# A change to a kernel

A Trainium2 kernel in Tile. Each change is traced through the code before it is run; then its result is given, and at the end why.

## The inputs

From the reference program:

~~~python
kernel_name = 'mk_decoder_preln_d1_seqx_r8_d90bc3'
~~~

The reference program's inputs, by name, type and shape:

~~~text
x: float32 [64, 64, 128]
ctx_1024: float32 [64, 64, 128]
L0_attn_W_DQ: float32 [128, 32]
L0_attn_b_DQ: float32 [32]
L0_attn_W_UQ: float32 [32, 1024]
L0_attn_b_UQ: float32 [1024]
L0_attn_W_DKV: float32 [128, 32]
L0_attn_b_DKV: float32 [32]
L0_attn_W_UK: float32 [32, 1024]
L0_attn_b_UK: float32 [1024]
L0_attn_W_UV: float32 [32, 1024]
L0_attn_b_UV: float32 [1024]
L0_attn_W_QR: float32 [32, 256]
L0_attn_b_QR: float32 [256]
L0_attn_W_KR: float32 [128, 32]
L0_attn_b_KR: float32 [32]
L0_attn_W_O: float32 [1024, 128]
L0_attn_b_O: float32 [128]
L0_xattn_Wg: float32 [128, 8]
L0_xattn_bg: float32 [8]
L0_xattn_W1: float32 [8, 128, 512]
L0_xattn_b1: float32 [8, 512]
L0_xattn_W2: float32 [8, 512, 128]
L0_xattn_b2: float32 [8, 128]
L0_ffn_gate_w: float32 [32, 128]
L0_ffn_gate_bias: float32 [32]
L0_ffn_w_gate: float32 [32, 64, 128]
L0_ffn_w_up: float32 [32, 64, 128]
L0_ffn_w_down: float32 [32, 128, 64]
L0_ffn_sh_gate: float32 [128, 128]
L0_ffn_sh_up: float32 [128, 128]
L0_ffn_sh_down: float32 [128, 128]
~~~

## The kernel

This version passes the check below. Parts that the changes do not touch are left out, as marked.

~~~python
import math
from contextlib import ExitStack
import concourse.bass as bass
import concourse.tile as tile
from concourse import mybir
from concourse.masks import make_identity
from concourse._compat import with_exitstack
F32 = mybir.dt.float32
F32R = mybir.dt.float32r
BF16 = mybir.dt.bfloat16
I32 = mybir.dt.int32
U32 = mybir.dt.uint32
DRAM = bass.MemoryType.DRAM
AF = mybir.ActivationFunctionType
ALU = mybir.AluOpType
AX = mybir.AxisListType
PSUM = bass.MemoryType.PSUM
P = 128
D = 128
B, S = 64, 64
TOK = B * S
TB = 512
NBLK = TOK // TB
NB = TB // S
NT = TB // P
NTT = TOK // P
H = 8
NQ = H // 2
DC = 32
DK = DC + 1
KA = DC + 2 * DK
HG = 3
NG = (H + HG - 1) // HG
EX = 8
TOPK = 2
XT = 512
XC = XT // P
NX = (TOPK * TOK + EX * (XT - 1)) // XT
FC = 4
ER = 32
NCH = ER // 2
GR = 8
EPS = 1e-5
NEVER = -3.0e38
@with_exitstack
def decoder_kernel(ctx: ExitStack, tc: tile.TileContext, a: dict, out: bass.AP):
    nc = tc.nc
    wp = ctx.enter_context(tc.tile_pool(name="weights", bufs=1))
    sm = ctx.enter_context(tc.tile_pool(name="small", bufs=1))
    dram = ctx.enter_context(tc.tile_pool(name="dram", bufs=1, space=DRAM))
    def load(pool, name, shape, src=None, eng=None):
        t = pool.tile(shape, F32, tag=name, name=name)
        (eng or nc.sync).dma_start(out=t, in_=a[name] if src is None else src)
        return t
    def in_tiles(ap, blk):
        return ap[blk * TB : (blk + 1) * TB, :].rearrange("(n p) d -> p n d", p=P)
    xs = wp.tile([P, NTT, D], F32, tag="xs", name="xs")
    def xblk(blk):
        return xs[:, blk * NT : (blk + 1) * NT, :]
    nc.sync.dma_start(out=xblk(0), in_=in_tiles(a["x"], 0))
    ident = wp.tile([P, P], F32, tag="ident", name="ident")
    make_identity(nc, ident)
    neg_half = wp.tile([P, NT], F32, tag="neg_half", name="neg_half")
    nc.gpsimd.memset(neg_half, -0.5)
    def per_row(ap, shape):
        return ap.unsqueeze(ap.ndim).to_broadcast(shape)
    def pair(pool, name, shape):
        return [pool.tile(shape, F32R, tag=name + x, name=name + x) for x in "hl"]
    def split(hi, lo, src, hi_eng=None, lo_eng=None):
        if hi_eng is nc.vector:
            nc.vector.tensor_copy(hi, src)
        else:
            nc.scalar.copy(hi, src)
        (lo_eng or nc.vector).tensor_tensor(lo, src, hi, ALU.subtract)
    def mm3(out, w, x, start, stop):
        nc.tensor.matmul(out, lhsT=w[0], rhs=x[0], start=start, stop=False)
        nc.tensor.matmul(out, lhsT=w[0], rhs=x[1], start=False, stop=False)
        nc.tensor.matmul(out, lhsT=w[1], rhs=x[0], start=False, stop=stop)
    def moments(x):
        nt = x.shape[1]
        stats = sm.tile([P, NT, 6], F32, tag="stats", name="stats", bufs=2)
        mv = sm.tile([P, NT, 2], F32, tag="mv", name="mv", bufs=3)
        for n in range(nt):
            nc.vector.bn_stats(stats[:, n, :], x[:, n, :])
            nc.vector.bn_aggr(mv[:, n, :], stats[:, n, :])
        ve = sm.tile([P, NT], F32, tag="ve", name="ve", bufs=2)
        nc.vector.tensor_scalar(ve[:, 0:nt], mv[:, 0:nt, 1], EPS, None, ALU.add)
        rstd = sm.tile([P, NT], F32, tag="rstd", name="rstd", bufs=3)
        nc.gpsimd.tensor_tensor(rstd[:, 0:nt], ve[:, 0:nt], neg_half[:, 0:nt], ALU.pow)
        return mv, rstd
    def scaled(x, mv, rstd, pool, tag, bufs):
        xn = pool.tile([P, x.shape[1], D], F32, tag=tag, name=tag, bufs=bufs)
        for n in range(x.shape[1]):
            nc.vector.tensor_scalar(xn[:, n, :], x[:, n, :], mv[:, n, 0:1], rstd[:, n : n + 1], ALU.subtract, ALU.mult)
        return xn
    def scaled_act(x, mv, rstd, pool, tag, bufs):
        n = x.shape[1]
        off = sm.tile([P, NT], F32, tag="off", name="off", bufs=2)
        nc.vector.scalar_tensor_tensor(off[:, 0:n], mv[:, 0:n, 0], -1.0, rstd[:, 0:n], ALU.mult, ALU.mult)
        xn = pool.tile([P, n, D], F32, tag=tag, name=tag, bufs=bufs)
        for i in range(n):
            nc.scalar.activation(
                xn[:, i, :], x[:, i, :], AF.Identity, bias=off[:, i : i + 1], scale=rstd[:, i : i + 1]
            )
        return xn
    def transposed(src, ps, tag, cols=NT):
        pt = ps.tile([D, cols * P], F32, tag=tag, name="pt")
        for n in range(cols):
            nc.tensor.transpose(pt[:, n * P : (n + 1) * P], src[:, n, :], ident)
        return pt
    def transposed_back(yT, ps, tag, cols=NT):
        pt = ps.tile([P, cols, D], F32, tag=tag, name="pt")
        for n in range(cols):
            nc.tensor.transpose(pt[:, n, :], yT[:, n * P : (n + 1) * P], ident)
        return pt
    def drain(g):
        for _ in g:
            pass
    def together(main, n_main, side, n_side):
        done = 0
        for i, _ in enumerate(main):
            while side is not None and done < (i + 1) * n_side / n_main:
                if next(side, "end") == "end":
                    side = None
                done += 1
        if side is not None:
            drain(side)
    slots = dram.tile([NX * XT, D], F32, tag="slots", name="slots")
    results = dram.tile([NX * XT, D], F32, tag="results", name="results")
    slot = [wp.tile([P, NTT], U32, tag=f"slot{k}", name=f"slot{k}") for k in range(TOPK)]
    weight = [wp.tile([P, NTT], F32, tag=f"weight{k}", name=f"weight{k}") for k in range(TOPK)]
    expert = wp.tile([P, NX], I32, tag="expert", name="expert")
    tri = wp.tile([P, EX * EX], F32, tag="tri", name="tri")
    ctx_a = ExitStack()
    wa = ctx_a.enter_context(tc.tile_pool(name="attn_w", bufs=1))
    aa = ctx_a.enter_context(tc.tile_pool(name="attn_a", bufs=2))
    ps = ctx_a.enter_context(tc.tile_pool(name="ps_attn", bufs=1, space=PSUM))
    rt = ctx_a.enter_context(tc.tile_pool(name="route", bufs=1))
    ctx_p = ExitStack()
    prep = ctx_p.enter_context(tc.tile_pool(name="prep", bufs=1))
# ... lines 141 to 147 left out
    m = prep.tile([P, H, KA], F32, tag="m_f", name="m_f")
# ... lines 149 to 161 left out
    vo = wa.tile([S + 1, NQ, D], F32, tag="vo", name="vo")
    b_k = wa.tile([HG * DK, NG], F32, tag="b_k", name="b_k")
    bs_k = prep.tile([KA, H], F32, tag="bs_k", name="bs_k")
    def context(blk):
        t = rt.tile([D, TB], F32, tag="ctx", name="ctx", bufs=3)
        nc.sync.dma_start(out=t, in_=a["ctxT"][:, blk * TB : (blk + 1) * TB])
        return t
# ... lines 169 to 172 left out
    def groups():
        return [(g, HG * g, min(HG, H - HG * g)) for g in range(NG)]
    UB = 2
    units = [[0], [1]] + [[b, b + 1] for b in range(2, NBLK, UB)]
    kz2 = [wa.tile([KA, H, UB * NB, S], F32R, tag="kz0", name="kz0")]
    cq2 = [wa.tile([KA, UB * NB, 2, S], F32R, tag=f"cq{k}", name=f"cq{k}") for k in range(2)]
    zb2 = [wa.tile([P, UB * NB, 2, DC], F32, tag=f"zb{k}", name=f"zb{k}") for k in range(2)]
    az3 = [wa.tile([S + 1, NQ, P], F32, tag=f"az{k}", name=f"az{k}") for k in range(3)]
    def blank(k, eng):
        eng.memset(cq2[k].bitcast(F32)[:, :, 1, :], 0.0)
        eng.memset(zb2[k], 0.0)
    def place(blk):
        return (0 if blk < 2 else blk // UB % 2), blk % UB * NB
    def seqs(blk):
        return slice(place(blk)[1], place(blk)[1] + NB)
    SL = 5
    agenda = {}
    def plan(at, fn, *args):
        agenda.setdefault(at, []).append((fn, args))
    def prepare_scores():
        for i in range(2):
            hs = slice(i * H // 2, (i + 1) * H // 2)
            pm = ps.tile([DC, H // 2, KA], F32, tag="a", name="pm", bufs=2)
# ... lines 196 to 200 left out
        pb = ps.tile([KA, H], F32, tag="e", name="pbs")
# ... lines 202 to 204 left out
    def prepare_packed():
        once = slice(DC, DC + DK)
        for t, ts in zip(m_hl, ms_hl):
            nc.gpsimd.tensor_copy(t, ts[:, :, once])
        pb = ps.tile([HG * DK, NG, HG], F32, tag="e", name="pb")
        for g, h, n in groups():
            nc.tensor.matmul(
                pb[0 : n * DK, g, 0:n], lhsT=w1q[:, h : h + n, :].rearrange("p h c -> p (h c)"),
                rhs=b_uk[:, h : h + n], start=True, stop=True,
            )
        for g, h, n in groups():
            t = prep.tile([HG * DK, HG], F32, tag="b_own", name="b_own", bufs=NG)
            nc.vector.tensor_tensor(t[0 : n * DK, 0:n], pb[0 : n * DK, g, 0:n], own[0 : n * DK, 0:n], ALU.mult)
            nc.vector.tensor_reduce(b_k[0 : n * DK, g : g + 1], t[0 : n * DK, 0:n], AX.X, ALU.add)
    def prepare_values():
        pv = ps.tile([S, NQ, D], F32, tag="a", name="pv", bufs=2)
        for q in range(NQ):
            for j in range(2):
                h = 2 * q + j
                nc.tensor.matmul(pv[:, q, :], lhsT=w_uv[:, h, :], rhs=w_o[:, h, :], start=j == 0, stop=j == 1)
        nc.scalar.copy(vo[0:S], pv)
    def prepare_offset():
        pb = ps.tile([1, D], F32, tag="e", name="pbx")
        for h in range(H):
            nc.tensor.matmul(pb, lhsT=b_uv[:, h : h + 1], rhs=w_o[:, h, :], start=h == 0, stop=False)
        for q in range(NQ):
            nc.tensor.matmul(pb, lhsT=b_v[0:S], rhs=vo[0:S, q, :], start=False, stop=q == NQ - 1)
        nc.vector.tensor_tensor(vo[S : S + 1, 0, :], pb, b_o, ALU.add)
    lns, xTs, zs, held = {}, {}, {}, {}
    def ln_moments(blk, part):
        if part == 0:
            lns[blk] = [
                sm.tile(s, F32, tag=n, name=n, bufs=3)
                for n, s in (("l_stats", [P, NT, 6]), ("l_mv", [P, NT, 2]), ("l_rstd", [P, NT]), ("l_off", [P, NT]))
            ]
        stats, mv, rstd, off = lns[blk]
        if part < 2:
            for n in range(2 * part, 2 * part + 2):
                nc.vector.bn_stats(stats[:, n, :], xblk(blk)[:, n, :])
        elif part == 2:
            for n in range(NT):
                nc.vector.bn_aggr(mv[:, n, :], stats[:, n, :])
            nc.vector.tensor_scalar(rstd, mv[:, :, 1], EPS, None, ALU.add)
            nc.gpsimd.tensor_tensor(rstd, rstd, neg_half, ALU.pow)
        else:
            nc.vector.scalar_tensor_tensor(off, mv[:, :, 0], -1.0, rstd, ALU.mult, ALU.mult)
    def ln_scale(blk, part):
        if part == 0:
            held["xn", blk] = aa.tile([P, NT, D], F32, tag="xn", name="xn", bufs=1)
        _, _, rstd, off = lns[blk]
        for n in range(2 * part, 2 * part + 2):
            nc.scalar.activation(
                held["xn", blk][:, n, :], xblk(blk)[:, n, :], AF.Identity, bias=off[:, n : n + 1],
                scale=rstd[:, n : n + 1],
            )
    def x_turned(blk, part):
        if part == 0:
            held["x", blk] = transposed_in(held.pop(("xn", blk)))
        elif part == 1:
            xTs[blk] = aa.tile([D, TB], F32, tag="xT", name="xT", bufs=2)
            nc.scalar.copy(xTs[blk], held.pop(("x", blk)))
    def transposed_in(xn):
        pt = ps.tile([D, TB], F32, tag="a", name="pt", bufs=2)
        for n in range(NT):
            nc.tensor.transpose(pt[:, n * P : (n + 1) * P], xn[:, n, :], ident)
        return pt
    def queries(blk, part):
        cq = cq2[place(blk)[0]][:, seqs(blk), 0, :]
        if part == 0:
            pq = held["q", blk] = ps.tile([KA, NB, S], F32, tag="a", name="pq", bufs=2)
            nc.tensor.matmul(pq.rearrange("p b t -> p (b t)"), lhsT=w_cq, rhs=xTs[blk], start=True, stop=True)
        elif part == 1:
            nc.scalar.activation(cq, held["q", blk], AF.Identity, bias=b_cq[0:KA])
        else:
            pq = held.pop(("q", blk))
            nc.vector.scalar_tensor_tensor(cq[0:DC], pq[0:DC], b_cq[0:DC], cq[0:DC], ALU.add, ALU.subtract)
    def latents(blk, part):
        unit = blk // UB if blk > 1 else -blk
        if part == 0:
            if unit not in zs:
                zs.clear()
                zs[unit] = aa.tile([P, UB, TB], F32R, tag="z", name="z", bufs=1)
            pz = held["z", blk] = ps.tile([P, TB], F32, tag="a", name="pz", bufs=2)
            nc.tensor.matmul(pz, lhsT=w_z, rhs=xTs[blk], start=True, stop=True)
        z = zs[unit][:, blk % UB]
        if part == 1:
            nc.scalar.activation(z, held["z", blk], AF.Identity, bias=b_z)
        elif part == 2:
            pz = held.pop(("z", blk))
            nc.vector.scalar_tensor_tensor(z[S:P], pz[S:P], b_z[S:P], z[S:P], ALU.add, ALU.subtract)
    def head_keys(h, part):
        kz = kz2[0][:, h, seqs(0), :]
        if part == 0:
            pk = held["k", h] = ps.tile([KA, NB, S], F32, tag="a", name="pks", bufs=2)
            o, z = pk.rearrange("p b t -> p (b t)"), zs[0]
            nc.tensor.matmul(o, lhsT=ms_hl[0][:, h, :], rhs=z[:, 0], start=True, stop=False)
            nc.tensor.matmul(o, lhsT=ms_hl[1][0:S, h, :], rhs=z[0:S, 0], start=False, stop=True)
        elif part == 1:
            nc.scalar.activation(kz, held["k", h], AF.Identity, bias=bs_k[:, h : h + 1])
        else:
            pk = held.pop(("k", h))
            r = slice(2 * DC, KA - 1)
            nc.vector.scalar_tensor_tensor(kz[r], pk[r], bs_k[r, h : h + 1], kz[r], ALU.add, ALU.subtract)
    def group_keys(u, g, i, part):
        h0, hn = HG * g, min(HG, H - HG * g)
        unit, rows, b = units[u], hn * DK, b_k[0 : hn * DK, g : g + 1]
        if part == 0:
            if i == 0:
                held["kk", u, g] = [
                    aa.tile([HG * DK, UB, TB], F32R, tag=f"kk{x}", name=f"kk{x}", bufs=2) for x in "hl"
                ]
            pk = held["pk", u, g, i] = ps.tile([HG * DK, TB], F32, tag="a", name="pk", bufs=2)
            w = [t[:, h0 : h0 + hn, :].rearrange("p h c -> p (h c)") for t in m_hl]
            z = zs[unit[0] // UB if unit[0] > 1 else -unit[0]][:, unit[i] % UB]
            nc.tensor.matmul(pk[0:rows], lhsT=w[0], rhs=z, start=True, stop=False)
            nc.tensor.matmul(pk[0:rows], lhsT=w[1][0:S], rhs=z[0:S], start=False, stop=True)
        elif part == 1:
            nc.scalar.activation(
                held["kk", u, g][0][0:rows, i], held["pk", u, g, i][0:rows], AF.Identity, bias=b
            )
        else:
            pk, kk = held.pop(("pk", u, g, i)), held["kk", u, g]
            nc.vector.scalar_tensor_tensor(kk[1][0:rows, i], pk[0:rows], b, kk[0][0:rows, i], ALU.add, ALU.subtract)
            if i == len(unit) - 1:
                n, kz = len(unit), kz2[place(unit[0])[0]]
                all_seqs = slice(seqs(unit[0]).start, seqs(unit[-1]).stop)
                d = [dram.tile([HG * DK, UB * TB], F32, tag=f"kd{x}", name=f"kd{x}", bufs=3) for x in "hl"]
                for x, t in zip(d, kk):
                    nc.sync.dma_start(
                        out=x[0:rows, 0 : n * TB], in_=t[0:rows, 0:n].rearrange("c i t -> c (i t)").bitcast(F32)
                    )
                for r0, width, x in ((0, DC, d[0]), (DC, DK, d[0]), (DC + DK, DK, d[1])):
                    nc.sync.dma_start(
                        out=kz[r0 : r0 + width, h0 : h0 + hn, all_seqs, :].rearrange("c h b t -> c h (b t)").bitcast(F32),
                        in_=x[0:rows, 0 : n * TB].rearrange("(h c) t -> c h t", c=DK)[0:width],
                    )
                held.pop(("kk", u, g))
    def block_values(blk, part):
        k, s0 = place(blk)
        if part == 0:
            pv = held["v", blk] = ps.tile([P, NT, DC], F32, tag="e", name="pv")
            for t in range(NT):
                nc.tensor.matmul(
                    pv[:, t, :], lhsT=xTs[blk][:, t * P : (t + 1) * P], rhs=w_z[:, 0:DC], start=True, stop=True
                )
        else:
            o = part - 1
            for j in range(2):
                nc.scalar.copy(
                    zb2[k][j * S : (j + 1) * S, s0 + o : s0 + NB : 2, j, :], held["v", blk][o * S : (o + 1) * S]
                )
    scale = 1.0 / math.sqrt(D + DC)
    prs, ats, atTs, pus, pos, pts = {}, {}, {}, {}, {}, {}
    def tile_place(t):
        k, s0 = place(t // NT)
        return k, s0 + t % NT * 2
    def scores(t):
        k, s0 = tile_place(t)
        prs[t] = ps.tile([P, H, S], F32, tag="b", name="pr", bufs=2)
        for i in range(2):
            nc.tensor.matmul(
                prs[t], lhsT=cq2[k].rearrange("p b k t -> p (b k t)")[:, (2 * s0 + i) * S : (2 * s0 + i + 2) * S],
                rhs=kz2[k][:, :, s0 + i, :], start=i == 0, stop=i == 1,
            )
    mxs, dens = {}, {}
    def largest(t):
        mxs[t] = sm.tile([P, H], F32, tag="amx", name="amx", bufs=2)
        nc.vector.tensor_reduce(mxs[t], prs[t], AX.X, ALU.max)
    def relative(t):
        shape = [P, H, S]
        ats[t] = aa.tile(shape, F32, tag="at", name="at", bufs=4)
        nc.vector.tensor_tensor(ats[t], prs.pop(t), per_row(mxs.pop(t), shape), ALU.subtract)
    def exponent(t):
        nc.scalar.activation(ats[t], ats[t], AF.Exp, scale=scale)
    def total(t):
        dens[t] = sm.tile([P, H], F32, tag="aden", name="aden", bufs=2)
        nc.vector.tensor_reduce(dens[t], ats[t], AX.X, ALU.add)
    def divided(t):
        nc.vector.reciprocal(dens[t], dens[t])
        nc.gpsimd.tensor_tensor(ats[t], ats[t], per_row(dens.pop(t), [P, H, S]), ALU.mult)
    def turned(t):
        pts[t] = ps.tile([P, NQ, P], F32, tag="c", name="pt_at")
        at = ats.pop(t)
        for q in range(NQ):
            nc.tensor.transpose(pts[t][:, q, :], at[:, 2 * q : 2 * q + 2, :].rearrange("p h t -> p (h t)"), ident)
    def turned_copy(t):
        atTs[t] = aa.tile([P, NQ, P], F32, tag="atT", name="atT")
        nc.scalar.copy(atTs[t], pts.pop(t))
    def values(t):
        k, s0 = tile_place(t)
        pu = pus[t] = ps.tile([S, NQ, P], F32, tag="u", name="pu")
        atT = atTs.pop(t)
        for i in range(2):
            r = slice(i * S, (i + 1) * S)
            nc.tensor.matmul(
                pu[:, :, r], lhsT=zb2[k][:, s0 + i].rearrange("p j c -> p (j c)"), rhs=atT[:, :, r],
                start=True, stop=True,
            )
    def values_copy(t):
        nc.scalar.copy(az3[t % 3][0:S], pus.pop(t))
    def added(t):
        az = az3[t % 3]
        pos[t] = ps.tile([P, D], F32, tag="d", name="po")
        for q in range(NQ):
            r = slice(0, S + 1 if q == 0 else S)
            nc.tensor.matmul(pos[t], lhsT=az[r, q, :], rhs=vo[r, q, :], start=q == 0, stop=q == NQ - 1)
    def summed(t):
        nc.vector.tensor_tensor(xs[:, t, :], pos.pop(t), xs[:, t, :], ALU.add)
    two, rows, todo, sent = {}, {}, [], []
    def two_group(t):
        return (t, 1) if t >= NTT - NT else (t // NT * NT, NT)
    def two_stats(t):
        g, n = two_group(t)
        if g == t:
            two[g] = [
                sm.tile(s, F32, tag=k, name=k, bufs=4)
                for k, s in (("t_mv", [P, NT, 2]), ("t_rstd", [P, NT]), ("t_off", [P, NT]))
            ]
            rows[g] = aa.tile([P, n, D], F32, tag=f"xo{n}", name="xo", bufs=4)
        stats = sm.tile([P, 6], F32, tag="t_stats", name="t_stats", bufs=2)
        nc.vector.bn_stats(stats, xs[:, t, :])
        nc.vector.bn_aggr(two[g][0][:, t - g, :], stats)
    def two_scale(g, n, part):
# ... lines 428 to 431 left out
        elif part == 1:
            nc.vector.scalar_tensor_tensor(off[:, 0:n], mv[:, 0:n, 0], -1.0, rstd[:, 0:n], ALU.mult, ALU.mult)
        else:
            i = part - 2
            nc.scalar.activation(
# ... lines 437 to 439 left out
    def send(g, i):
        for k in range(TOPK):
            d = nc.gpsimd.indirect_dma_start(
                out=slots[:, :], out_offset=bass.IndirectOffsetOnAxis(ap=slot[k][:, g + i : g + i + 1], axis=0),
                in_=rows[g][:, i, :], in_offset=None,
            )
            for j in sent:
                tc.declare_no_dep(d.ins, j.ins, reason="every slot is written once")
            sent.append(d)
    shape8 = [P, NTT, EX]
    def rt_tile(name, shape, dtype=F32):
        return rt.tile(shape, dtype, tag=name, name=name)
    lg, top, idx = rt_tile("lg", shape8), rt_tile("top8", shape8), rt_tile("idx8", shape8, U32)
    count, ones_b, tri_b = rt_tile("count", [P, 32]), rt_tile("ones_b", [P, P], BF16), rt_tile("tri_b", [P, P], BF16)
    zero = rt_tile("zero", [P, D])
    def routing_constants():
        nc.gpsimd.memset(ones_b, 1.0)
        nc.gpsimd.memset(tri_b, 1.0)
        nc.gpsimd.affine_select(
            out=tri_b, in_=tri_b, compare_op=ALU.is_gt, fill=0.0, base=0, pattern=[[1, P]], channel_multiplier=-1
        )
        nc.gpsimd.iota(count, [[1, 32]], channel_multiplier=0, allow_small_or_imprecise_dtypes=True)
        nc.gpsimd.memset(zero, 0.0)
    def logits(blk):
        pl = ps.tile([P, NT, EX], F32, tag="e", name="pl")
        cx = ctxs.pop(blk)
        for n in range(NT):
            nc.tensor.matmul(pl[:, n, :], lhsT=cx[:, n * P : (n + 1) * P], rhs=wg, start=True, stop=True)
        if blk + 3 < NBLK:
            ctxs[blk + 3] = context(blk + 3)
        s = slice(blk * NT, (blk + 1) * NT)
        nc.vector.tensor_tensor(lg[:, s], pl, bg.unsqueeze(1).to_broadcast([P, NT, EX]), ALU.add)
    def best(blk):
        for n in range(blk * NT, (blk + 1) * NT):
            nc.vector.max(top[:, n, :], lg[:, n, :])
        for n in range(blk * NT, (blk + 1) * NT):
            nc.vector.max_index(idx[:, n, :], top[:, n, :], lg[:, n, :])
    def routing():
        ex = rt_tile("ex", [P, NTT])
        nc.vector.tensor_tensor(ex, top[:, :, 1], top[:, :, 0], ALU.subtract)
        best2 = rt_tile("best2", [P, TOPK, NTT])
        for k in range(TOPK):
            nc.vector.tensor_copy(best2[:, k, :], idx[:, :, k])
        yield
        nc.scalar.activation(ex, ex, AF.Exp)
        one = [rt_tile(f"one{k}", shape8) for k in range(TOPK)]
        numbers = count[:, 0:EX].unsqueeze(1).to_broadcast(shape8)
        for k in range(TOPK):
            nc.vector.tensor_tensor(one[k], numbers, per_row(best2[:, k, :], shape8), ALU.is_equal)
        mask = rt_tile("mask", shape8, BF16)
        nc.vector.tensor_tensor(mask, one[0], one[1], ALU.add)
        yield
        pp = ps.tile(shape8, F32, tag="a", name="pp", bufs=2)
        nc.tensor.matmul(
            pp.rearrange("p n e -> p (n e)"), lhsT=tri_b, rhs=mask.rearrange("p n e -> p (n e)"),
            start=True, stop=False,
        )
        for s in range(1, NTT):
            nc.tensor.matmul(
                pp[:, s:].rearrange("p n e -> p (n e)"), lhsT=ones_b,
                rhs=mask[:, 0 : NTT - s].rearrange("p n e -> p (n e)"), start=False, stop=s == NTT - 1,
            )
        mine = rt_tile("mine", [P, EX])
        nc.vector.tensor_reduce(mine, mask.rearrange("p n e -> p e n"), AX.X, ALU.add)
        mine_b = rt_tile("mine_b", [P, EX], BF16)
        nc.vector.tensor_copy(mine_b, mine)
        pos = rt_tile("pos", shape8)
        nc.vector.tensor_copy(pos, pp)
        yield
        pn = ps.tile([P, EX], F32, tag="e", name="pn")
# ... lines 510 to 517 left out
        tiles = rt_tile("tiles", [P, EX])
# ... lines 519 to 529 left out
        nc.vector.tensor_scalar(base, base, float(XT), None, ALU.mult)
        nc.vector.tensor_tensor(pos, pos, base.unsqueeze(1).to_broadcast(shape8), ALU.add)
        yield
        for k in range(TOPK):
# ... lines 534 to 545 left out
    def blank_slots(i):
        nc.sync.dma_start(
            out=slots[i * XT : (i + 1) * XT, :].rearrange("(p r) d -> p r d", p=P),
            in_=zero.unsqueeze(1).to_broadcast([P, XC, D]),
        )
    MANUAL = {mybir.EngineType.PE, mybir.EngineType.DVE, mybir.EngineType.Activation}
    manual = tc.manual_schedule(engines=MANUAL)
    manual.__enter__()
    idle = wp.tile([P, TB], BF16, tag="idle", name="idle")
    nc.vector.memset(idle, 0.0)
    warm = ps.tile([P, TB], F32, tag="b", name="warm", bufs=2)
    for i in range(12):
        nc.tensor.matmul(warm, lhsT=idle[:, 0:P], rhs=idle, start=True, stop=True)
    tiny = sm.tile([P, 1], F32, tag="tiny", name="tiny")
    nc.scalar.activation(tiny, neg_half[:, 0:1], AF.Exp)
    blank(0, nc.vector)
    for i in range(3):
        ln_moments(0, i)
    blank(1, nc.gpsimd)
    for k in range(3):
        nc.gpsimd.memset(az3[k][S : S + 1, 0, :], 1.0)
    routing_constants()
    prepare_scores()
    ln_moments(0, 3)
    for i in range(2):
        ln_scale(0, i)
    for i in range(2):
        x_turned(0, i)
    split(*ms_hl, m, hi_eng=nc.vector)
    for part in range(3):
        latents(0, part)
    for part in range(3):
        queries(0, part)
    w1q = prep.tile([P, H, DK], F32, tag="w1q", name="w1q")
    nc.gpsimd.tensor_copy(w1q, w_uq[:, :, DC : DC + DK])
    for i in range(H + 2):
        for part in (2, 1, 0):
            if 0 <= i - part < H:
                head_keys(i - part, part)
    for i in range(3):
        block_values(0, i)
    scores(0)
    prepare_packed()
    ln_moments(1, 0)
    ln_moments(1, 1)
    ln_moments(1, 2)
    prepare_values()
    ln_moments(1, 3)
    prepare_offset()
    ln_scale(1, 0)
    ln_scale(1, 1)
    def job(at, fn, *args):
        plan(at, fn, *args, 0)
        plan(at + 1, fn, *args, 1)
        plan(at + 3, fn, *args, 2)
    def plan_ln(at, blk):
        for i in range(4):
            plan(at + (0, 1, 2, 4)[i], ln_moments, blk, i)
        for i in range(2):
            plan(at + 6 + i, ln_scale, blk, i)
    def plan_values(at, blk):
        for i in range(3):
            plan(at + i, block_values, blk, i)
    def plan_unit(u, at):
        unit = units[u]
        for g in range(NG):
            for i in range(len(unit)):
                job(at, group_keys, u, g, i)
                at += STEP
        for b in unit:
            job(at, queries, b)
            plan_values(at + 1, b)
            at += STEP
        return at
    def plan_start(at, unit):
        for i, b in enumerate(unit):
            plan_ln(at - 9 + 4 * i, b)
        for fn in (x_turned, latents):
            for b in unit:
                job(at, fn, b)
                at += STEP
        return at
    STEP = 2
    job(0, x_turned, 1)
    job(2, latents, 1)
    at = plan_unit(1, 4)
    for i, b in enumerate(units[2]):
        plan_ln(at - 9 + 4 * i, b)
    plan(at - 2, lambda: nc.sync.dma_start(out=xs[:, 4 * NT :, :], in_=a["x"][4 * TB :, :].rearrange("(n p) d -> p n d", p=P)))
    for fn in (x_turned, latents):
        for b in units[2]:
            job(at, fn, b)
            at += STEP
    for u in range(2, len(units)):
        at = max(at, units[u - 1][0] * NT * SL + 1)
        at = plan_unit(u, at)
        if u + 1 < len(units):
            at = max(at + 2, units[u - 1][0] * NT * SL + 20)
            at = plan_start(at, units[u + 1])
    def route():
        for b in range(NBLK):
            logits(b)
            yield
            best(b)
            yield
        yield from routing()
    for i in range(NX):
        plan(2 + i // 2, blank_slots, i)
    routes = route()
    routed = False
    def each(fn, t):
        if 0 <= t < NTT:
            fn(t)
    def now(at):
        nonlocal routed
        for fn, args in agenda.pop(at, ()):
            fn(*args)
        if not routed and at >= ROUTE:
            routed = next(routes, "end") == "end"
    ROUTE = 3
    SENDS = 2
    t = 0
    while t < NTT + 5 or agenda:
        assert not agenda or min(agenda) >= SL * t, min(agenda)
        if t == 3:
            ctx_p.close()
            stg = ctx_a.enter_context(tc.tile_pool(name="staged", bufs=1))
            kz2.append(stg.tile([KA, H, UB * NB, S], F32R, tag="kz1", name="kz1"))
        each(values, t - 3)
        each(scores, t + 1)
        each(largest, t)
        now(SL * t)
        each(values_copy, t - 3)
        each(relative, t)
        each(turned, t - 2)
        now(SL * t + 1)
        each(exponent, t)
        each(turned_copy, t - 2)
        each(summed, t - 5)
        each(total, t - 1)
        now(SL * t + 2)
        each(divided, t - 1)
        each(added, t - 4)
        each(two_stats, t - 5)
        now(SL * t + 3)
        if 0 <= t - 5 < NTT:
            g, n = two_group(t - 5)
            if t - 5 == g + n - 1:
                for i, at in enumerate((4, 7, *range(8, 8 + n))):
                    plan(SL * t + at, two_scale, g, n, i)
        now(SL * t + 4)
        if routed:
            for _ in range(SENDS):
                if todo:
                    send(*todo.pop(0))
        t += 1
    manual.__exit__(None, None, None)
# ... lines 703 to 705 left out
    wf = ctx.enter_context(tc.tile_pool(name="ffn_w", bufs=1))
# ... lines 707 to 711 left out
    xa = ctx_x.enter_context(tc.tile_pool(name="expert_a", bufs=2))
    ps = ctx_x.enter_context(tc.tile_pool(name="ps_expert", bufs=2, space=PSUM))
    def ffn_weights():
        def one(pr, at, src):
            st = xa.tile([P, 512], F32, tag="st", name="st")
            if src.ndim == 2:
                v = st[:, 0 : src.shape[-1]]
            else:
                v = st[:, 0 : src.shape[-1] * src.shape[-2]].rearrange("p (c d) -> p c d", d=src.shape[-1])
            nc.sync.dma_start(out=v, in_=src)
            split(at(pr[0]), at(pr[1]), v)
        one(gate_w, lambda t: t, a["gate_w"])
        yield
        for k in [NCH, *range(0, NCH, 4)]:
            s = slice(k, k + (1 if k == NCH else 4))
            for pr, n in ((f_gate, "f_gate"), (f_up, "f_up"), (f_down, "f_down")):
                one(pr, lambda t: t[:, s, :], a[n][:, s, :])
                yield
    def fetch(i):
        e = nc.sync.value_load(expert[0:1, i : i + 1], min_val=0, max_val=EX - 1)
        st = xa.tile([P, 2, FC * P], F32, tag="ws", name="ws")
# ... lines 733 to 737 left out
        w = xa.tile([P, 2, 2, FC * P], F32R, tag="w", name="w", bufs=3)
        split(w[:, 0], w[:, 1], st, hi_eng=nc.vector, lo_eng=nc.gpsimd)
        b = xa.tile([P, FC + 1], F32, tag="b", name="b", bufs=3)
        nc.sync.dma_start(out=b, in_=a["b12"][bass.ds(e, 1)].rearrange("o p k -> (o p) k"))
        x = xa.tile([P, XC, D], F32, tag="x", name="x", bufs=3)
        nc.sync.dma_start(out=x, in_=slots[i * XT : (i + 1) * XT, :].rearrange("(p c) d -> p c d", c=XC))
        return w, b, x
    def expert_tiles():
        fetched = {i: fetch(i) for i in range(2)}
        xTs = {}
        def turn(i):
            pt = transposed(fetched[i][2], ps, "t", XC)
            xTs[i] = [xa.tile([D, XT], F32R, tag=f"xT{k}", name=f"xT{k}") for k in "hl"]
            split(*xTs[i], pt)
        turn(0)
        hs, pys = {}, {}
        def finish(i):
            yT = xa.tile([D, XT], F32, tag="yT", name="yT")
            nc.scalar.activation(yT, pys.pop(i), AF.Identity, bias=fetched[i][1][:, FC : FC + 1])
            return yT
        def store(i, yT):
            pt = transposed_back(yT, ps, "t", XC)
            y = xa.tile([P, XC, D], F32, tag="y", name="y")
            nc.scalar.copy(y, pt)
            nc.sync.dma_start(out=results[i * XT : (i + 1) * XT, :].rearrange("(p c) d -> p c d", c=XC), in_=y)
        def up(i, f):
            w, b, _ = fetched[i]
            ph = ps.tile([P, XT], F32, tag="ph", name="ph", bufs=3)
            s = slice(f * P, (f + 1) * P)
            mm3(ph, (w[:, 0, 0, s], w[:, 1, 0, s]), xTs[i], True, True)
            h = xa.tile([P, XT], F32, tag="h", name="h", bufs=3)
            nc.scalar.activation(h, ph, AF.Relu, bias=b[:, f : f + 1])
            hs[i, f] = [xa.tile([P, XT], F32R, tag=f"h{k}", name=f"h{k}", bufs=4) for k in "hl"]
            split(*hs[i, f], h, hi_eng=nc.vector if f % 2 else None)
        def down(i, f):
            if f == 0:
                pys[i] = ps.tile([D, XT], F32, tag="py", name="py")
            w = fetched[i][0]
            s = slice(f * P, (f + 1) * P)
            mm3(pys[i], (w[:, 0, 1, s], w[:, 1, 1, s]), hs.pop((i, f)), f == 0, f == FC - 1)
        steps = [(i, f) for i in range(NX) for f in range(FC)]
        lag = 2
        y = {}
        for k in range(len(steps) + lag + 3):
            if k < len(steps):
                i, f = steps[k]
                if f == 0 and i + 2 < NX:
                    fetched[i + 2] = fetch(i + 2)
                up(i, f)
                if f == 1 and i + 1 < NX:
                    turn(i + 1)
            if 0 <= k - lag < len(steps):
                i, f = steps[k - lag]
                down(i, f)
                if f == FC - 1:
                    y[i] = finish(i)
            if k - lag - 2 >= 0 and (k - lag - 2) % FC == FC - 1 and (k - lag - 2) // FC < NX:
                i = (k - lag - 2) // FC
                store(i, y.pop(i))
                fetched.pop(i)
            yield
    together(expert_tiles(), NX * FC, ffn_weights(), 18)
    ctx_x.close()
    fa = ctx.enter_context(tc.tile_pool(name="ffn_a", bufs=2))
    ps = ctx.enter_context(tc.tile_pool(name="ps_ffn", bufs=1, space=PSUM))
    gathered = {}
    def gather(blk, n, k):
        if n == 0 and k == 0:
            gathered[blk] = [fa.tile([P, NT, D], F32, tag=f"g{k}", name=f"g{k}") for k in range(TOPK)]
        t = blk * NT + n
        nc.gpsimd.indirect_dma_start(
            out=gathered[blk][k][:, n, :], out_offset=None, in_=results[:, :],
            in_offset=bass.IndirectOffsetOnAxis(ap=slot[k][:, t : t + 1], axis=0),
        )
    CH = NCH + 1
    def chunk(q):
        blk, k = divmod(q, CH)
        return blk, (k if blk == NBLK - 1 else (k - 1) % CH)
    xTs, pts, cds, cs, pgu, gus, hs, accs = {}, {}, {}, {}, {}, {}, {}, {}
    def routed_weights(xT):
        shape = [P, NT, ER]
        def tiny(name, shape):
            return sm.tile(shape, F32, tag=name, name=name)
        pl = ps.tile(shape, F32, tag="t", name="pl")
# ... lines 822 to 824 left out
        yield
        scores = tiny("scores", shape)
        nc.scalar.activation(scores, pl, AF.Sigmoid)
        yield
        sc = tiny("sc", shape)
        nc.vector.tensor_tensor(sc, scores, gate_b.unsqueeze(1).to_broadcast(shape), ALU.add)
        yield
        g4 = sc.rearrange("p n (g k) -> p (n g) k", k=4)
# ... lines 833 to 837 left out
        best = tiny("best", [P, NT, GR])
        nc.vector.tensor_reduce(best.rearrange("p n g -> p (n g)"), pairs, AX.X, ALU.max)
        yield
        top4 = tiny("top4", [P, NT, GR])
        for n in range(NT):
            nc.vector.max(top4[:, n, :], best[:, n, :])
        yield
        nc.vector.memset(top4[:, :, 4:GR], NEVER)
# ... lines 846 to 862 left out
        for n in range(NT):
            nc.vector.max(top[:, n, :], masked[:, n, :])
        yield
        for n in range(NT):
# ... lines 867 to 870 left out
        yield
        nc.vector.tensor_tensor(c, c, scores, ALU.mult)
        yield
        den = tiny("den", [P, NT])
# ... lines 875 to 883 left out
        pt = ps.tile([ER, TB], F32, tag="t", name="pt")
# ... lines 885 to 887 left out
        cT = fa.tile([ER, TB], F32, tag="c32T", name="c32T")
        nc.scalar.copy(cT, pt)
        d = dram.tile([ER, TB], F32, tag="c32d", name="c32d", bufs=2)
        nc.sync.dma_start(out=d, in_=cT)
        yield d
    def warm_up(n):
        t = ps.tile([P, TB], F32, tag="ps", name="warm", bufs=6)
        for _ in range(n):
            nc.tensor.matmul(t, lhsT=idle[:, 0:P], rhs=idle, start=True, stop=True)
    WARM = (5, 5, 5, 2)
    def normal(blk, n):
# ... lines 899 to 905 left out
        stats = sm.tile([P, 6], F32, tag="fstats", name="fstats", bufs=2)
        nc.vector.bn_stats(stats, x)
        yield
        mv = sm.tile([P, 2], F32, tag="fmv", name="fmv", bufs=3)
        nc.vector.bn_aggr(mv, stats)
        yield
        rstd = sm.tile([P, 1], F32, tag="frstd", name="frstd", bufs=3)
# ... lines 913 to 916 left out
        off = sm.tile([P, 1], F32, tag="foff", name="foff", bufs=2)
# ... lines 918 to 920 left out
        xn = fa.tile([P, D], F32, tag="xn", name="xn")
        nc.scalar.activation(xn, x, AF.Identity, bias=off, scale=rstd)
        for _ in range(Y[2]):
            yield
        if n == 0:
            xTs[blk] = [fa.tile([D, TB], F32R, tag=f"xT{k}", name=f"xT{k}", bufs=3) for k in "hl"]
            pts[blk] = ps.tile([D, TB], F32, tag="t", name="pt")
        s = slice(n * P, (n + 1) * P)
        pt = pts[blk][:, s]
        nc.tensor.transpose(pt, xn, ident)
        if blk == 0:
            warm_up(WARM[n])
        for _ in range(Y[3]):
            yield
        nc.scalar.copy(xTs[blk][0][:, s], pt)
        for _ in range(Y[4]):
            yield
        nc.vector.tensor_tensor(xTs[blk][1][:, s], pt, xTs[blk][0][:, s], ALU.subtract)
        yield
    APART = 3
    Y = (2, 2, 2, 2, 2)
    PARTS = 5 + sum(Y) + (NT - 1) * APART
    def start(blk):
        tiles = []
        for i in range(PARTS):
            if i % APART == 0 and i // APART < NT:
                tiles.append(normal(blk, i // APART))
            for g in list(tiles):
                if next(g, "end") == "end":
                    tiles.remove(g)
            yield
        for cds[blk] in routed_weights(xTs[blk]):
            yield
    def up(q):
        blk, k = chunk(q)
        pgu[q] = [ps.tile([P, TB], F32, tag="ps", name=n, bufs=6) for n in ("pg", "pu")]
        for p, w in zip(pgu[q], (f_gate, f_up)):
            mm3(p, (w[0][:, k, :], w[1][:, k, :]), xTs[blk], True, True)
    def gate(q):
        gus[q] = fa.tile([P, TB], F32, tag="g", name="g", bufs=GB)
        nc.scalar.activation(gus[q], pgu[q][0], AF.Silu)
    def gated(q):
        nc.vector.tensor_tensor(gus[q], gus[q], pgu.pop(q)[1], ALU.mult)
    def combine(blk, i):
        cs[blk, i] = fa.tile([P, 2, TB], F32, tag="c", name="c", bufs=3)
        rows = cds[blk].rearrange("(k j) t -> j k t", j=2)
        for j in range(2):
            nc.sync.dma_start(
                out=cs[blk, i][j * 64 : (j + 1) * 64], in_=rows[j, 2 * i : 2 * i + 2, :].partition_broadcast(64)
            )
    def weighted(q):
        blk, k = chunk(q)
        if k < NCH:
            nc.gpsimd.tensor_tensor(gus[q], gus[q], cs[blk, k // 2][:, k % 2, :], ALU.mult)
    def high(q):
        hs[q] = [fa.tile([P, TB], F32R, tag=f"h{i}", name=f"h{i}", bufs=8) for i in "hl"]
        nc.scalar.copy(hs[q][0], gus[q])
    def low(q):
        nc.vector.tensor_tensor(hs[q][1], gus.pop(q), hs[q][0], ALU.subtract)
    def down(q):
        blk, k = chunk(q)
        if q % CH == 0:
            accs[blk] = ps.tile([D, TB], F32, tag="acc", name="acc")
        mm3(accs[blk], (f_down[0][:, k, :], f_down[1][:, k, :]), hs.pop(q), q % CH == 0, q % CH == CH - 1)
    def end(blk):
        yT = fa.tile([D, TB], F32, tag="yT", name="yT", bufs=1)
        acc = accs.pop(blk)
        x, to = xblk(blk), in_tiles(out, blk)
        halves = 2 if blk == NBLK - 1 else 1
        width = NT // halves
        for i in range(halves):
# ... lines 992 to 995 left out
        pt = ps.tile([P, NT, D], F32, tag="t", name="pt")
# ... lines 997 to 1003 left out
    FAST = 9
    HOLD, RATE, START1, GB, OFF, ENDS = 7, 0.6, 4, 13, 4, 3
    def weigh_at(q):
        if 0 < q < CH:
            return max(q + 1, HOLD + int((q - 1) * RATE))
        return q + 1
    ctx.enter_context(tc.manual_schedule(engines={
# ... lines 1011 to 1025 left out
    NQC = NBLK * CH
    at = {}
    for q in range(NQC):
        w = weigh_at(q)
        for i, part in enumerate((weighted, high, low, down)):
            at.setdefault(w + (0, 2, 2, 4)[i], {}).setdefault(part, []).append(q)
        if chunk(q)[1] % 2 == 0 and chunk(q)[1] < NCH:
            c = w - 5 if q >= CH else max(w - 5, HOLD - 1)
            if q >= 7:
                c = max(c, weigh_at(q - 5))
            at.setdefault(c, {}).setdefault(combine, []).append(q)
    starts, ends = [first], []
    def parts():
        for g in list(starts):
            for _ in range(2 if s < FAST else 1):
                if g in starts and next(g, "end") == "end":
                    starts.remove(g)
    for s in range(NQC + 8):
        now = at.get(s, {})
        for b in range(1, NBLK):
            if s == (START1 if b == 1 else (b - 1) * CH - OFF):
                starts.append(start(b))
        for q in now.get(high, ()):
# ... lines 1049 to 1057 left out
        b, i = s // CH + 2, s % CH - 2
        if b < NBLK and 0 <= i < NT * TOPK:
            gather(b, i // TOPK, i % TOPK)
        if s < NQC:
# ... lines 1062 to 1077 left out
def laid_out(i):
# ... lines 1079 to 1081 left out
    def c(v):
        return np.ascontiguousarray(v)
    at, xa, ff = "L0_attn_", "L0_xattn_", "L0_ffn_"
    stack = [*range(DC), *range(DK), *range(DK)]
    def heads(w, b, width):
        return np.concatenate([w, b[None]], 0).reshape(DK, H, width).transpose(2, 1, 0)[:, :, stack]
    def flat(v):
        return v.reshape(P, -1)
    def column(v):
        return np.concatenate([v, np.zeros(P - len(v), f)])[:, None]
    def per_head(w):
        return w.reshape(DC, H, D).transpose(2, 1, 0)
# ... lines 1094 to 1098 left out
    b_dq, one = g[at + "b_DQ"], np.ones(1, f)
    def columns(routed, shared):
        m = np.concatenate([routed.reshape(ER * 64, D), shared], 0)
        return c(m.reshape(NCH + 1, P, D).transpose(2, 0, 1))
    down = np.concatenate(
# ... lines 1104 to 1134 left out
def kernel(**inputs):
# ... lines 1136 to 1139 left out
    for name, v in laid_out(inputs).items():
        arrays[f"in_{name}"] = v
        aps[name] = nc.dram_tensor(f"in_{name}", v.shape, mybir.dt.from_np(v.dtype), kind="ExternalInput").ap()
    out = nc.dram_tensor("out_x", (TOK, D), F32, kind="ExternalOutput").ap()
# ... lines 1144 to 1148 left out
~~~

## The check

Each version is built for the chip and then run in the instruction-level simulator with its race detector on. The run must end, and the outputs must be finite and agree with the reference within bounds. A version can fail by a data race, a semaphore race, a deadlock, NaN or inf, wrong values, a read of memory that it has not written, or a refusal by the build. The simulator fills memory that was never written with NaN and refuses most reads of bytes that still belong to an earlier tile. Tile gives a tile its slot at its first write; tiles of one tag take their slots in the order in which the code first writes them, while other ready work may be reordered; a deadlock over slots is found when the kernel is built.

## Change 1, to the kernel above

~~~diff
--- before.py
+++ after.py
@@ -230,7 +230,7 @@
         for q in range(NQ):
             nc.tensor.matmul(pb, lhsT=b_v[0:S], rhs=vo[0:S, q, :], start=False, stop=q == NQ - 1)
         nc.vector.tensor_tensor(vo[S : S + 1, 0, :], pb, b_o, ALU.add)
-    lns, xTs, zs, held = {}, {}, {}, {}
+    lns, xTs, zs, held, done = {}, {}, {}, {}, {('k', 0)}
     def ln_moments(blk, part):
         if part == 0:
             lns[blk] = [
@@ -250,7 +250,7 @@
             nc.vector.scalar_tensor_tensor(off, mv[:, :, 0], -1.0, rstd, ALU.mult, ALU.mult)
     def ln_scale(blk, part):
         if part == 0:
-            held["xn", blk] = aa.tile([P, NT, D], F32, tag="xn", name="xn", bufs=1)
+            held["xn", blk] = aa.tile([P, NT, D], F32, tag="xn", name="xn", bufs=2)
         _, _, rstd, off = lns[blk]
         for n in range(2 * part, 2 * part + 2):
             nc.scalar.activation(
@@ -277,6 +277,7 @@
             nc.scalar.activation(cq, held["q", blk], AF.Identity, bias=b_cq[0:KA])
         else:
             pq = held.pop(("q", blk))
+            done.add(('q', blk))
             nc.vector.scalar_tensor_tensor(cq[0:DC], pq[0:DC], b_cq[0:DC], cq[0:DC], ALU.add, ALU.subtract)
     def latents(blk, part):
         unit = blk // UB if blk > 1 else -blk
@@ -339,6 +340,8 @@
                         in_=x[0:rows, 0 : n * TB].rearrange("(h c) t -> c h t", c=DK)[0:width],
                     )
                 held.pop(("kk", u, g))
+                if g == NG - 1:
+                    done.update(('k', b) for b in unit)
     def block_values(blk, part):
         k, s0 = place(blk)
         if part == 0:
@@ -353,6 +356,9 @@
                 nc.scalar.copy(
                     zb2[k][j * S : (j + 1) * S, s0 + o : s0 + NB : 2, j, :], held["v", blk][o * S : (o + 1) * S]
                 )
+            if o:
+                held.pop(("v", blk))
+                done.add(('v', blk))
     scale = 1.0 / math.sqrt(D + DC)
     prs, ats, atTs, pus, pos, pts = {}, {}, {}, {}, {}, {}
     def tile_place(t):
@@ -360,6 +366,7 @@
         return k, s0 + t % NT * 2
     def scores(t):
         k, s0 = tile_place(t)
+        assert {('q', t // NT), ('k', t // NT)} <= done, (t, done)
         prs[t] = ps.tile([P, H, S], F32, tag="b", name="pr", bufs=2)
         for i in range(2):
             nc.tensor.matmul(
@@ -392,6 +399,7 @@
         nc.scalar.copy(atTs[t], pts.pop(t))
     def values(t):
         k, s0 = tile_place(t)
+        assert ('v', t // NT) in done, t
         pu = pus[t] = ps.tile([S, NQ, P], F32, tag="u", name="pu")
         atT = atTs.pop(t)
         for i in range(2):
@@ -489,7 +497,7 @@
         mask = rt_tile("mask", shape8, BF16)
         nc.vector.tensor_tensor(mask, one[0], one[1], ALU.add)
         yield
-        pp = ps.tile(shape8, F32, tag="a", name="pp", bufs=2)
+        pp = ps.tile(shape8, F32, tag="e", name="pp")
         nc.tensor.matmul(
             pp.rearrange("p n e -> p (n e)"), lhsT=tri_b, rhs=mask.rearrange("p n e -> p (n e)"),
             start=True, stop=False,
@@ -578,22 +586,23 @@
         queries(0, part)
     w1q = prep.tile([P, H, DK], F32, tag="w1q", name="w1q")
     nc.gpsimd.tensor_copy(w1q, w_uq[:, :, DC : DC + DK])
-    for i in range(H + 2):
+    jobs = [(head_keys, h) for h in range(H)] + [(x_turned, 1), (latents, 1), (queries, 1)]
+    for i in range(len(jobs) + 2):
         for part in (2, 1, 0):
-            if 0 <= i - part < H:
-                head_keys(i - part, part)
+            if 0 <= i - part < len(jobs):
+                fn, x = jobs[i - part]
+                fn(x, part)
+        if i < 4:
+            ln_moments(1, i)
+        if 4 <= i < 6:
+            ln_scale(1, i - 4)
+        if i == H + 1:
+            scores(0)
     for i in range(3):
         block_values(0, i)
-    scores(0)
     prepare_packed()
-    ln_moments(1, 0)
-    ln_moments(1, 1)
-    ln_moments(1, 2)
     prepare_values()
-    ln_moments(1, 3)
     prepare_offset()
-    ln_scale(1, 0)
-    ln_scale(1, 1)
     def job(at, fn, *args):
         plan(at, fn, *args, 0)
         plan(at + 1, fn, *args, 1)
@@ -613,9 +622,12 @@
                 job(at, group_keys, u, g, i)
                 at += STEP
         for b in unit:
-            job(at, queries, b)
-            plan_values(at + 1, b)
-            at += STEP
+            if b == 1:
+                plan_values(at, b)
+            else:
+                job(at, queries, b)
+                plan_values(at + 1, b)
+                at += STEP
         return at
     def plan_start(at, unit):
         for i, b in enumerate(unit):
@@ -626,18 +638,16 @@
                 at += STEP
         return at
     STEP = 2
-    job(0, x_turned, 1)
-    job(2, latents, 1)
-    at = plan_unit(1, 4)
+    at = max(plan_unit(1, 0), 8)
     for i, b in enumerate(units[2]):
-        plan_ln(at - 9 + 4 * i, b)
+        plan_ln(2 * i, b)
     plan(at - 2, lambda: nc.sync.dma_start(out=xs[:, 4 * NT :, :], in_=a["x"][4 * TB :, :].rearrange("(n p) d -> p n d", p=P)))
     for fn in (x_turned, latents):
         for b in units[2]:
             job(at, fn, b)
             at += STEP
     for u in range(2, len(units)):
-        at = max(at, units[u - 1][0] * NT * SL + 1)
+        at = max(at + 1, units[u - 1][0] * NT * SL + 1 if u > 2 else 0)
         at = plan_unit(u, at)
         if u + 1 < len(units):
             at = max(at + 2, units[u - 1][0] * NT * SL + 20)
@@ -660,7 +670,7 @@
         nonlocal routed
         for fn, args in agenda.pop(at, ()):
             fn(*args)
-        if not routed and at >= ROUTE:
+        if not routed and at >= ROUTE and not any(k[0] == "v" for k in held):
             routed = next(routes, "end") == "end"
     ROUTE = 3
     SENDS = 2
~~~

### Trace

**Step 1. The hunks, in order.**
- `done` is a new Python set, initially `{('k', 0)}`.
- SBUF tag `xn` in pool `aa` goes from `bufs=1` to `bufs=2`.
- `queries`, `group_keys` and `block_values` record in `done`; `block_values` also pops `held["v", blk]`.
- `scores` and `values` gain asserts at build time.
- `pp` in `routing` moves from PSUM tag `a` (2 banks) to tag `e` (1 bank).
- The prologue loop interleaves block 1's `x_turned`, `latents`, `queries`, layer norm and `scores(0)` with `head_keys`.
- `plan_unit` skips queries for block 1. Units 1 and 2 start earlier, as does the load of blocks 4 onward.
- `now` holds the routing back while a `"v"` key is in `held`.

**Step 2. Prologue loop by hand.** `jobs` has 8 + 3 = 11 entries, so `i` runs 0..12 and each i executes parts 2, 1, 0.
- i=0: `head_keys(0,0)`, then `ln_moments(1,0)`.
- i=3: `ln_moments(1,3)` reads the rstd that part 2 made at i=2.
- i=4, 5: `ln_scale(1,0)` and `ln_scale(1,1)` fill `held["xn",1]`.
- i=8: `head_keys(6,2)`, `head_keys(7,1)`, `x_turned(1,0)`, which pops xn.
- i=9: `head_keys(7,2)`, `x_turned(1,1)` writes `xTs[1]`, then `latents(1,0)` reads it; after that `scores(0)`.
- i=10: `x_turned(1,2)` matches no branch; `latents(1,1)`; `queries(1,0)`.
- i=11: `latents(1,2)`, `queries(1,1)`. i=12: `queries(1,2)`.

Every read of a `held` entry follows its creation.

**Step 3. Does `zs.clear()` pull z from under `head_keys`?** Block 1 has unit -1, so `latents(1,0)` at i=9 clears `zs[0]` and creates another tile of tag `z`, `bufs=1`. The last use of `zs[0]` is `head_keys(7,0)` at i=7. The new z is first written at i=10, behind that matmul. `group_keys` for unit 1 takes `zs[-unit[0]]`, key -1, column 1, which `latents(1, ...)` filled. Closed.

**Step 4. Tag `a` in the prologue, two banks under a manual order.** k6 is taken at i=6 and last read at i=8 part 2; k7 lives i=7..9. x takes k6's bank at i=8, after part 2 in the code. z takes k7's bank at i=9, after `head_keys(7,2)`. q takes x's bank at i=10, x having been copied at i=9. `pv` of `prepare_values` takes z's bank, last read at i=11. Each new write has its release earlier in the order, so no engine waits on something behind itself.

**Step 5. `scores(0)` before `block_values(0)`.** It needs cq of block 0 (`queries(0, 0..2)` earlier) and all heads of kz; `head_keys(7,2)` runs at i=9 before the `if i == H + 1` line. The assert wants `('q',0)` and `('k',0)`, both present. Columns of cq for block 1 are `seqs(1)` = 8..15, apart from sequences 0 and 1. `values(0)` comes at t=3, long after `('v',0)`.

**Step 6. Agenda, first units.** `plan_unit(1, 0)` places group keys at 0, 2, 4 and values at 6, 7, 8, and returns 6; `at` = 8. `plan_ln(0,2)` and `plan_ln(2,3)` give scales at 6, 7 and 8, 9. The load of blocks 4 onward sits at 6. `x_turned` is at 8 and 10, latents at 12 and 14, `at` = 16. For u=2, `at` = max(17, 0) = 17.

Does xn collide? `ln_scale(3,0)` at 8 was planned before `x_turned(2,0)` at 8, so xn of blocks 2 and 3 are alive together. With one slot the activation would wait for a transpose fed by a later activation. The `bufs=2` line closes it: block 3 takes block 1's slot, released by i=8 of the prologue.

`l_stats` and its companions have three slots; block 3 reuses block 0's, finished before. `xT`: `xTs[2]` at 9 reuses block 0's slot, whose last reader is `block_values(0,0)`; `xTs[3]` at 11 reuses block 1's, last read by `block_values(1,0)` at 6. z for unit 2 is written at 13, after group keys read the old one at 0, 2, 4.

**Step 7. Is `kz2[1]` there for unit 2?** `kz2.append` runs at t=3, before `now(15)`. The first use is `group_keys(2,0,1,2)` at 19+3=22. Closed. z readiness: `latents(2,2)` at 15 precedes 17; `latents(3,2)` at 17 precedes 19. Bank `a`: z2 is freed at 15 and taken at 17; z3 is freed at 17 and taken at 19.

**Step 8. Deadlines of the asserts.** Tile 4 is scored at t=3, time 15; `('k',1)` is set at 4+3=7, `('q',1)` in the prologue. Tile 8 is scored at time 35; keys finish at 27+3=30 and `queries(2,2)` at 32. Block 3's queries end at 34, needed at 55. Unit 3: `plan_start` at max(35, 40)=40 returns 48, keys begin at 49 and end at 62, q4 at 64, needed at 75. Unit 4 (last): start 67 returns 75, keys at max(76, 81)=81, ending 94, q6 at 96, needed at 115.

Overwrite before use: unit 3 writes kz at 54 or later, and tile 7 was scored at 30. `block_values(4,1)` is at 63, `values(7)` at 50. For unit 4, zb is written at 95 and `values(15)` is at 90. Closed.

**Step 9. `pp` on tag `e`.** Its size is 32·8·4 = 1024 B, inside a 2 KiB bank. Does it fall between `block_values` parts 0 and 2? The gate stops routing while a `"v"` key exists, and the pop at `o == 1` removes it. Block 1 pauses routing at 6 and 7; blocks 2 and 3 at 30 to 33, where `block_values(2,2)` at 32 was planned before `block_values(3,0)`. `pp` is filled and copied to `pos` in one routing step, before `pn` is taken. Its group still opens with `start=True` on the first full-width matmul; the Trainium skill's PSUM page says such a matmul clears the bank's written bits, and nothing else shares that bank. The remaining lines of `routing` are partly left out.

**Step 10. Late routing.** Sixteen steps of logits and best run at 3, 4, 5, 8..20, then `routing()`. Rows for tiles 0..3 appear only after t=8. Four `xo` buffers of four tiles each give ample time.

**Step 11. Remaining places.** `x` and `fn` are rebound at kernel level; the nested functions shown use parameters or locals. All `held` keys are tuples, so `k[0]` is legal. Space: xn adds 4·128·4 = 2048 B per partition; the total cannot be formed, because pool `prep` is partly left out.

**Step 12. Weighing.** No fault was met. The riskiest new access is the xn of block 3 at slot time 8, closed by `bufs=2`; next is `pp` in the single `e` bank, closed by the `"v"` gate. The residual risk is the unseen SBUF total. The forecast is that the version passes.

Verdict before the run: it passes the check (chance of passing: 90 in 100).

### Result

The version passed the check.

## Why change 1 passed

A near version deadlocked:

~~~text
DeadlockException: Deadlock detected!
Tile pp_736 (needed by I-737, InstMatmult from kernel.py::500) is waiting for a slot of tag 'a' of pool 'ps_attn' (bufs=2); all of that tag's slots are held by pk_698, pk_733.
If the tiles on a line above must be live at the same time, raise bufs= for their tag or give some of them another tag.
  line 1153, in kernel: with tile.TileContext(nc, schedule_with_timeline_sim=True) as tc:
~~~

From that version to this one:

~~~diff
--- before.py
+++ after.py
@@ -353,10 +353,11 @@
         else:
             o = part - 1
-            if o:
-                done.add(('v', blk))
             for j in range(2):
                 nc.scalar.copy(
                     zb2[k][j * S : (j + 1) * S, s0 + o : s0 + NB : 2, j, :], held["v", blk][o * S : (o + 1) * S]
                 )
+            if o:
+                held.pop(("v", blk))
+                done.add(('v', blk))
     scale = 1.0 / math.sqrt(D + DC)
     prs, ats, atTs, pus, pos, pts = {}, {}, {}, {}, {}, {}
@@ -497,5 +498,5 @@
         nc.vector.tensor_tensor(mask, one[0], one[1], ALU.add)
         yield
-        pp = ps.tile(shape8, F32, tag="a", name="pp", bufs=2)
+        pp = ps.tile(shape8, F32, tag="e", name="pp")
         nc.tensor.matmul(
             pp.rearrange("p n e -> p (n e)"), lhsT=tri_b, rhs=mask.rearrange("p n e -> p (n e)"),
@@ -670,5 +671,5 @@
         for fn, args in agenda.pop(at, ()):
             fn(*args)
-        if not routed and at >= ROUTE:
+        if not routed and at >= ROUTE and not any(k[0] == "v" for k in held):
             routed = next(routes, "end") == "end"
     ROUTE = 3
~~~

The place most easily broken is `pp`, the routing matmul group. `group_keys` holds a `pk` bank of tag `a` from part 0 at T until part 2 at T+3, and the next job starts at T+2, so both banks are held in slot T+2. Without the gate, the sixteen logits/best steps fill slots 3..18 and `pp` comes at 21. Unit 2's jobs start at 17, 19 and 21, so those of 19 and 21 hold both banks, likely `pk_698` and `pk_733` of the message.

The first would be released by part 2 at 22, a vector instruction. `nc.vector.tensor_copy(pos, pp)` stands before it in the manual order and needs `pp`, which closes the cycle. With the gate `pp` moves to 23, where the jobs of 21 and 23 hold both banks, so the gate alone would leave the same overlap (not run). The line that removes it is `pp = ps.tile(shape8, F32, tag="e", name="pp")`.

Tag `e` has one bank. `pos` is copied from `pp` before the yield, ahead of `pn`. The pop at `if o:` and the `k[0] == "v"` test keep routing out while `pv` is live. The run does not isolate whether that gate is needed. That held slots plus the manual order decide the case comes from the message and the code.

On a chip. No chip run of this version is shown, and a pass in the simulator leaves that open.

The trace in hindsight. The forecast was right. Step 9 decided it: one `e` bank, `pp` copied within its own routing step, routing held while a `"v"` key exists. It did not say why tag `a` fails, two `pk` tiles live at the routing slot. Recounted: routing steps at 3, 4, 5 and 8..20, `pp` at 23, 1024 B, unit 2 keys from 17 to 30. One reason in step 6 is false: with one `xn` slot, `ln_scale(3, 0)` at 8 would wait for the transposes of block 2, and these are fed by `ln_scale(2, 0)` and `ln_scale(2, 1)` at 6 and 7, which are earlier activations. The code therefore shows a wait there and no cycle, and no run shown tests `bufs=1`. Step 9 on `routing` and step 11 on space rested partly on left-out lines; step 10's "ample time" was not counted. The pass settles for this check the unseen space total, the `xo` buffers and the prologue's bank order. Step 12 ranked the `xn` pair first, while the near run shows `pp` as the place that broke.

To carry over. When a job schedule under manual order is moved, list which PSUM slots of a tag are held at the slot where another generator takes a tile of that tag, and whether the release stands behind an instruction that needs the new tile.
